# A change to a kernel

A Trainium2 kernel in raw Bass. Each change is traced through the code before it is run; then its result is given, and at the end why.

## The inputs

From the reference program:

~~~python
kernel_name = 'mk_seq_postln_d2_jaxref_r8_aa3fa8'
~~~

The reference program's inputs, by name, type and shape:

~~~text
L0_attn_x: float32 [4, 512, 128]
L0_attn_W_dkv: float32 [128, 32]
L0_attn_W_uk: float32 [32, 512]
L0_attn_W_uv: float32 [32, 512]
L0_attn_W_dq: float32 [128, 64]
L0_attn_W_uq: float32 [64, 512]
L0_attn_W_qr: float32 [64, 256]
L0_attn_W_kr: float32 [128, 32]
L0_attn_W_out: float32 [512, 128]
L0_attn_idx_wq: float32 [128, 256]
L0_attn_idx_wk: float32 [128, 64]
L0_attn_idx_w: float32 [4]
L0_attn_raw_delta: float32 [16]
L0_ffn_input_ids: int32 [2, 64]
L0_ffn_gate_w: float32 [16, 128]
L0_ffn_gate_b: float32 [16]
L0_ffn_w13: float32 [16, 128, 128]
L0_ffn_w2: float32 [16, 128, 64]
L0_ffn_w13_s: float32 [128, 128]
L0_ffn_w2_s: float32 [128, 64]
L1_attn_in_proj_w: float32 [512, 128]
L1_attn_conv_w: float32 [256, 1, 4]
L1_attn_conv_b: float32 [256]
L1_attn_x_proj_w: float32 [40, 256]
L1_attn_dt_proj_w: float32 [256, 8]
L1_attn_dt_proj_b: float32 [256]
L1_attn_A_log: float32 [256, 16]
L1_attn_D: float32 [256]
L1_attn_out_proj_w: float32 [128, 256]
L1_ffn_wg: float32 [128, 8]
L1_ffn_W: float32 [8, 128, 128]
L1_ffn_b: float32 [8, 128]
~~~

## The kernel

This version passes the check below. Parts that the changes do not touch are left out, as marked.

~~~python
from contextlib import ExitStack, contextmanager
import numpy as np
import concourse.bass as bass
from concourse import mybir
F32 = mybir.dt.float32
F16 = mybir.dt.float16
BF16 = mybir.dt.bfloat16
U32 = mybir.dt.uint32
ALU = mybir.AluOpType
ACT = mybir.ActivationFunctionType
AX = mybir.AxisListType
B, L, D = 4, 512, 128
P = 128
NT = L // P
# ... lines 15 to 23 left out
NE, INTER, TOP_E = 16, 64, 4
ROUTE = 2.5
DI, DS, DCONV, DTR = 256, 16, 4, 8
NE2 = 8
# ... lines 28 to 30 left out
ROWS_AHEAD = 4
LOG1P = (2.000000007877749, 0.6666631593507906, 0.4002485372356232, 0.2796141883332212, 0.28174657270344106)
class Signal:
    def __init__(self, sem, per, unit=1, first=0):
        self.sem, self.per, self.unit, self.first, self.k = sem, per, unit, first, 0
    def up(self):
        self.k = self.k % self.per + 1
        return self.unit
    def now(self, b):
        return self.at(b, self.k)
    def at(self, b, k):
        row, ahead = b if isinstance(b, tuple) else (b, 0)
        return row * (self.per * self.unit) + (self.first + k + ahead * self.per) * self.unit
# ... lines 44 to 49 left out
def build(nc, x, w128, w64, consts, setup_c, out, at128, at64, atc, ats):
    with ExitStack() as ctx:
        def sb(name, shape, dt=F32):
            return ctx.enter_context(nc.sbuf_tensor(name, shape, dt))
        def semaphore(name):
            return ctx.enter_context(nc.semaphore(name))
        def signal(name, per, unit=1, first=0):
            s = Signal(semaphore(name), per, unit, first)
            signals[name] = s
            return s
        signals = {}
        bank = [ctx.enter_context(nc.psum_tensor(f"bank{n}", [P, 512], F32)) for n in range(8)]
# ... lines 62 to 75 left out
        def w(name):
            return piece(W, at128, name)
# ... lines 78 to 94 left out
        one = sb("one", [P, 1])
        two = sb("two", [P, 1])
        eps = sb("eps", [P, 1])
        floor = sb("floor", [P, 1])
# ... lines 99 to 106 left out
        table = sb("table", [P, NT, 64])
        tparts = sb("tparts", [P, NT, 3, 64], BF16)
# ... lines 109 to 111 left out
        tres = score[:, :, :].rearrange("p a c -> p (a c)")[:, 0:512].rearrange("p (s n c) -> p s n c", s=2, n=NT)
# ... lines 113 to 158 left out
        XRT = sb("XRT", [P, L])
        Y2 = sb("Y2", [P, NT, D])
# ... lines 161 to 164 left out
        CB = big[:, :, :, :].rearrange("p k j t -> p (k j) t")
        SG = sb("SG", [P, 2, L])
        HT = sb("HT", [P, L])
        rt = HT[:, 0:6 * NT * NE].rearrange("p (k n e) -> p k n e", k=6, n=NT)
        req = SG[:, 1, 0:NT * NE * TOP_E].rearrange("p (n e k) -> p n e k", n=NT, e=NE)
        XP = sb("XP", [P, 2, L + DCONV - 1])
        SZ = sb("SZ", [P, 2, L])
        CV = sb("CV", [P, 2, L])
        U = sb("U", [P, 2, L])
        XD = sb("XD", [DTR + 2 * DS, L])
        CT = XD[0:NE, :]
# ... lines 176 to 179 left out
        ez, eu = big[:, 0, :, :], big[:, 1, :, :]
# ... lines 181 to 189 left out
        keep = sb("keep", [P, NT, NE2])
        gate = sb("gate", [P, NT, NE2])
        csum = sb("csum", [P, NE2])
# ... lines 193 to 198 stand in the diff
        idx_rows = nc.dram_tensor("idx_rows", [2, P * NREM], F16, kind="Internal").ap()
        comb_rows = nc.dram_tensor("comb_rows", [NE, L], F32, kind="Internal").ap()
        bc_rows = nc.dram_tensor("bc_rows", [2 * DS, L], F32, kind="Internal").ap()
# ... lines 202 to 206 left out
        hold_dve, hold_pe = semaphore("hold_vector"), semaphore("hold_tensor")
# ... lines 208 to 213 left out
        vec = signal("vector_step", PER["vec"])
        vec2 = signal("vector_step_rest", PER["vec2"])
        vec_k = signal("vector_step_keys", PER["vec_k"])
        act_s = signal("scalar_step", PER["act"])
        act_k = signal("scalar_step_keys", PER["act_k"])
        act2 = signal("scalar_step_rest", PER["act2"])
# ... lines 220 to 224 left out
        kr_sp = signal("kr_logs_ready", 1)
# ... lines 226 to 231 stand in the diff
        ix_used = signal("index_relu_used", 4 * NT)
# ... lines 233 to 280 left out
        comb_ok = signal("comb_ready", 1)
        ct_ps = signal("comb_t_in_psum", 1)
        ct_sb = signal("comb_t_in_sbuf", 1)
        ct_st = signal("comb_stored", 1, 16)
# ... lines 285 to 304 stand in the diff
        xd_sb = signal("xdbl_in_sbuf", 1)
# ... lines 306 to 325 left out
        gT_sb = signal("gates_t_in_sbuf", 1)
        bias_ps = signal("bias_in_psum", 1)
# ... lines 328 to 353 stand in the diff
            with fori(1, B - 1) as b:
# ... lines 355 to 361 left out
        def _(sp):
            def load(b):
                sp.dma_start(X[:, :, :], x[b].rearrange("(n p) d -> p n d", p=P)).then_inc(x_in.sem, x_in.up())
            def keys(b):
                for _ in range(KEY_PHASES):
                    yield
            def tiles(b, last=False):
                if not last:
                    sp.wait_ge(x_copied.sem, x_copied.at(b, 1))
                    sp.sem_inc(hold_sp, 1)
                    load(b + 1)
                for i in range(NT):
                    for _ in range(3):
                        yield
                    sp.wait_ge(idx_ok.sem, idx_ok.at(b, i + 1))
                    sp.dma_start(idx_rows[i % 2].rearrange("(q j) -> q j", j=NREM), idxh[:, :]).then_inc(idx_st.sem, idx_st.up())
                    sp.wait_ge(idx_st.sem, idx_st.at(b, i + 1))
                    of_chunk = idx_rows[i % 2].rearrange("(b c x) -> c b x", b=4, c=4)
                    for c in range(4):
                        sp.dma_start(ib[:, c, :].rearrange("p (b x) -> p b x", b=4),
                                     of_chunk[c].unsqueeze(0).to_broadcast([P, 4, 2 * P])).then_inc(ib_in[c].sem, ib_in[c].up())
                    for _ in range(TILE_PHASES - 4):
                        yield
                    if i == 0:
                        sp.wait_ge(attn_done.sem, attn_done.at(b, 0))
                    sp.wait_ge(psum_ok.sem, psum_ok.at(b, i + 1))
                    sp.wait_ge(ro_sb.sem, ro_sb.at(b, i + 1))
                    to = scr[i % 2].rearrange("(b x a) (h e) -> a b h x e", b=4, a=4, h=NH)
                    for a in range(4):
                        for bb in range(4):
                            p0 = 32 * a + 8 * bb
                            sp.dma_start(to[a, bb], RO[p0:p0 + 8, :, :]).then_inc(ro_st.sem, ro_st.up())
                    sp.wait_ge(ro_st.sem, ro_st.at(b, 16 * (i + 1)))
                    if i >= 1:
                        sp.wait_ge(on_ok.sem, on_ok.at(b, i))
                    sp.dma_start(RB[:, :, :].rearrange("p h e -> p (h e)"), scr[i % 2]).then_inc(rb_in.sem, rb_in.up())
                    yield
            def merges(b):
                for _ in range(MERGE_PHASES):
# ... lines 401 to 407 stand in the diff
                sp.wait_ge(ct_st.sem, ct_st.at(b, 1))
# ... lines 409 to 425 stand in the diff
                    for k in range(2):
                        src = bc_rows[k * DS + n:k * DS + n + 1, :].to_broadcast([P, L])
                        row_in = (b_in, c_in)[k][n % ROWS_AHEAD]
# ... lines 429 to 435 stand in the diff
# ... lines 436 to 448 left out
        def _(pe):
            mm = pe.matmul
            def turn(o, i_, k=P):
                return pe.transpose(o, i_, ident[0:k, 0:k])
# ... lines 453 to 464 left out
            def keys(b):
# ... lines 466 to 481 left out
                for i in range(NT):
                    mm(bank[0][:, i * 64:(i + 1) * 64], XT[:, i * P:(i + 1) * P], w("kv"), start=True, stop=True)
                for i in range(1, NT):
# ... lines 485 to 490 stand in the diff
                pe.sem_inc(hold_pe, 1)
                for i in range(NT):
                    m = turn(bank[1][:, i * P:(i + 1) * P], KD[:, i, :, :].rearrange("p a c -> p (a c)"))
                m.then_inc(kt_ps.sem, kt_ps.up())
                yield
            def tiles(b):
                for i in range(NT):
# ... lines 498 to 651 left out
# ... lines 652 to 657 stand in the diff
# ... lines 658 to 668 left out
            def rest(b, alone=False):
# ... lines 670 to 673 left out
                for i in range(NT):
# ... lines 675 to 714 stand in the diff
                yield
                pe.wait_ge(rT_sb.sem, rT_sb.at(b, 2))
                for k in range(2):
                    mm(bank[5 + k][:, :], w("inp")[:, k * P:(k + 1) * P], XRT[:, :], start=True, stop=True).then_inc(xz_ps.sem, xz_ps.up())
                yield
# ... lines 720 to 728 stand in the diff
                    m = mm(bank[7][0:40, :], w("xp")[:, j, :], U[:, j, :], start=(j == 0), stop=(j == 1))
# ... lines 730 to 733 left out
# ... lines 734 to 742 stand in the diff
# ... lines 743 to 750 left out
                for i in range(NT):
                    for j in range(2):
                        m = mm(bank[7][:, i * P:(i + 1) * P], YG[:, j, i * P:(i + 1) * P], w("op")[:, j, :],
# ... lines 754 to 765 stand in the diff
                    o = bank[7][:, 64 + i * NE2:64 + (i + 1) * NE2]
                    mm(o, tri_bf[:, :], mk_bf[:, i, :], start=True, stop=False)
# ... lines 768 to 772 left out
# ... lines 773 to 779 stand in the diff
                pe.sem_inc(hold_pe, 1)
# ... lines 781 to 793 stand in the diff
            for h in range(NH):
                m = mm(bank[0][0:64, h * DC:(h + 1) * DC], wh("uqT")[:, h, :], wh("ukT")[:, h, :],
# ... lines 796 to 805 left out
        def _(act):
# ... lines 807 to 813 left out
            def keys(b):
                act.wait_ge(xt_ps.sem, xt_ps.at(b, 1))
                A(XT[:, :], bank[0][:, :], ACT.Copy).then_inc(xt_sb.sem, xt_sb.up())
                yield
                for k, dst in enumerate((KI[:, :], QI[:, 0, :], QI[:, 1, :], CQ[:, :])):
                    act.wait_ge(proj_ps.sem, proj_ps.at(b, k + 1))
                    src = bank[1][0:64, :] if k == 3 else bank[1 + k][:, :]
                    A(dst, src, ACT.Copy).then_inc(proj_sb.sem, proj_sb.up())
                act.wait_ge(kv_ps.sem, kv_ps.at(b, 1))
# ... lines 823 to 828 stand in the diff
            def tiles(b):
                for i in range(NT):
# ... lines 831 to 929 left out
# ... lines 930 to 935 stand in the diff
                act.wait_ge(oT_ps.sem, oT_ps.at(b, NT))
                A(OT[:, :, :].rearrange("p a c -> p (a c)"), bank[4][:, 256:512], ACT.Copy).then_inc(oT_sb.sem, oT_sb.up())
                yield
            def norm_scale(b, k):
                act.wait_ge(var_ok.sem, var_ok.at(b, k))
                A(lnv[:, :], mv[:, :, 1], ACT.Ln, bias=eps[:, :]).then_inc(act2.sem, act2.up())
                act.wait_ge(act2.sem, act2.at(b, act2.k))
                A(rstd[:, :], lnv[:, :], ACT.Exp, scale=-0.5).then_inc(rstd_ok.sem, rstd_ok.up())
# ... lines 944 to 981 stand in the diff
                yield
                act.wait_ge(rT_ps.sem, rT_ps.at(b, 2))
                A(XRT[:, :], bank[5][:, :], ACT.Copy).then_inc(rT_sb.sem, rT_sb.up())
                yield
                for k in range(2):
                    act.wait_ge(xz_ps.sem, xz_ps.at(b, k + 1))
                    A(XP[:, k, DCONV - 1:], bank[5 + k][:, :], ACT.Copy).then_inc(xz_sb.sem, xz_sb.up())
# ... lines 989 to 1010 stand in the diff
                act.wait_ge(act2.sem, act2.now(b))
                A(dt_b, dt_a, ACT.Exp, scale=-1.0).then_inc(act2.sem, act2.up())
                act.wait_ge(act2.sem, act2.now(b))
# ... lines 1014 to 1019 stand in the diff
                for n in range(DS):
                    for j in range(2):
                        if n >= 2:
                            act.wait_ge(scan_ok.sem, scan_ok.at(b, n - 1))
                        decay = bank[2 * (n % 2) + j][:, :] if alone else dA[:, n % 2, j, :]
# ... lines 1025 to 1032 stand in the diff
                A(XRT[:, :], bank[5][:, :], ACT.Copy).then_inc(rT_sb.sem, rT_sb.up())
                yield
                act.wait_ge(pm_ok.sem, pm_ok.at(b, 1))
                A(pr[:, 1, :, :], pr[:, 0, :, :], ACT.Exp).then_inc(pe_ok.sem, pe_ok.up())
# ... lines 1037 to 1048 stand in the diff
            A(Aneg[:, :, :].rearrange("p a c -> p (a c)"), w("alog").rearrange("p a c -> p (a c)"),
              ACT.Exp).then_inc(s_seta, 1)
# ... lines 1051 to 1063 left out
        def _(pool):
            def keys(b):
                for _ in range(KEY_PHASES):
                    yield
            def tiles(b):
                pool.wait_ge(attn_done.sem, attn_done.at(b, 0))
                pool.wait_ge(x_in.sem, x_in.at(b, 1))
                pool.wait_ge(xt_ps.sem, xt_ps.at(b, 1))
                pool.sem_inc(hold_pool, 1)
                pool.tensor_copy(Y1[:, :, :], X[:, :, :]).then_inc(x_copied.sem, x_copied.up())
                for _ in range(NT * TILE_PHASES):
                    yield
            def merges(b):
                for _ in range(MERGE_PHASES):
                    yield
            def close(b):
# ... lines 1080 to 1096 stand in the diff
                        pool.wait_ge(del_ok.sem, del_ok.at(b, 1))
                        row_in = b_in[n % ROWS_AHEAD]
                        pool.wait_ge(row_in.sem, row_in.at(b, n // ROWS_AHEAD + 1))
# ... lines 1100 to 1108 left out
            rows_loop(keys, tiles, merges, close, rest, pool.Fori)
        @block.vector
# ... lines 1111 to 1116 stand in the diff
                    dve.wait_ge(ol_ps.sem, ol_ps.at(b[0], 2 * NT))
# ... lines 1118 to 1132 left out
                m.then_inc(vec_k.sem, vec_k.up())
                dve.wait_ge(vec_k.sem, vec_k.now(b))
                for k in range(2):
# ... lines 1136 to 1152 stand in the diff
                dve.wait_ge(vec.sem, vec.now(b))
                TT(dm[:, 0, :], ml[:, :], mj[:, :], ALU.subtract)
# ... lines 1155 to 1178 left out
            def tiles(b):
# ... lines 1180 to 1202 left out
                def top8(t, r):
# ... lines 1204 to 1213 left out
                    dve.wait_ge(vec.sem, vec.now(b))
                for i in range(NT):
# ... lines 1216 to 1221 stand in the diff
                    top8(i, 2)
# ... lines 1223 to 1304 left out
                    if i < NT - 1:
# ... lines 1306 to 1311 stand in the diff
                yield
            def norm_sums(b, Y):
                dve.sem_inc(hold_dve, 1)
                for i in range(NT):
                    m = dve.bn_stats(stats[:, i, :], Y[:, i, :])
                m.then_inc(vec2.sem, vec2.up())
                dve.wait_ge(vec2.sem, vec2.at(b, vec2.k))
                dve.sem_inc(hold_dve, 1)
                for i in range(NT):
                    m = dve.bn_aggr(mv[:, i, :], stats[:, i, :])
                m.then_inc(var_ok.sem, var_ok.up())
                dve.wait_ge(var_ok.sem, var_ok.at(b, var_ok.k))
# ... lines 1324 to 1329 left out
            def close(b):
# ... lines 1331 to 1334 left out
                norm_sums(b, Y1)
                dve.wait_ge(rest_done.sem, rest_done.at(b, 0))
# ... lines 1337 to 1342 stand in the diff
                dve.wait_ge(vec2.sem, vec2.now(b))
                dve.reciprocal(rt[:, 2, :, :], rt[:, 1, :, :]).then_inc(vec2.sem, vec2.up())
# ... lines 1345 to 1351 stand in the diff
                m.then_inc(vec2.sem, vec2.up())
# ... lines 1353 to 1373 left out
                STT(out=rt[:, 5, :, :], in0=rt[:, 4, :, :], scalar=ROUTE,
# ... lines 1375 to 1395 stand in the diff
                norm_sums(b, Y2)
# ... lines 1397 to 1401 left out
                for j in range(2):
# ... lines 1403 to 1406 left out
                    for k in range(1, DCONV):
                        done = cv_ok if k == DCONV - 1 else vec2
                        STT(out=CV[:, j, :], in0=XP[:, j, k:k + L], scalar=cw[:, k:k + 1], in1=CV[:, j, :],
                                 op0=ALU.mult, op1=ALU.add).then_inc(done.sem, done.up())
# ... lines 1411 to 1425 stand in the diff
                for j in range(2):
# ... lines 1427 to 1433 stand in the diff
                m.then_inc(dtx_ok.sem, dtx_ok.up())
# ... lines 1435 to 1444 left out
# ... lines 1445 to 1450 stand in the diff
                dve.wait_ge(vec2.sem, vec2.now(b))
                TT(DU[:, :, :], DEL[:, :, :], U[:, :, :], ALU.mult).then_inc(del_ok.sem, del_ok.up())
# ... lines 1453 to 1490 left out
# ... lines 1491 to 1496 stand in the diff
                norm_sums(b, Y2)
# ... lines 1498 to 1543 left out
# ... lines 1544 to 1549 stand in the diff
                dve.wait_ge(vec2.sem, vec2.now(b))
                for i in range(NT):
                    for k in range(2):
# ... lines 1553 to 1564 stand in the diff
# ... lines 1565 to 1618 left out
            dve.sem_inc(attn_done.sem, 1)
            dve.sem_inc(rest_done.sem, 1)
# ... lines 1621 to 1631 stand in the diff
        a = np.asarray(a)
        where[name] = (off, a.shape[0], a.shape[1:])
# ... lines 1634 to 1673 left out
    rows = lambda v: np.broadcast_to(v[None, :], (P, v.shape[0]))
# ... lines 1675 to 1706 left out
~~~

## The check

Each version is built for the chip and then run in the instruction-level simulator with its race detector on. The run must end, and the outputs must be finite and agree with the reference within bounds. A version can fail by a data race, a semaphore race, a deadlock, NaN or inf, wrong values, a read of memory that it has not written, or a refusal by the build. The simulator fills memory that was never written with NaN and refuses most reads of bytes that still belong to an earlier tile.

## Change 1, to the kernel above

~~~diff
--- before.py
+++ after.py
@@ -193,6 +193,7 @@
         SG_turn = (SG, G[:, :, :].rearrange("p (k n) c -> p k (n c)", k=2),
                    GT[:, 0, :, :].rearrange("p (k n) c -> p k (n c)", k=2))
         HT_turn = (HT[:, :], KI[:, :], XT[:, :])
+        GU_turn = (U[:, 0, :], U[:, 1, :], SZ[:, 0, :])
         GTs = CT[0:NE2, :]
         OUT = CV[:, :, :].rearrange("p j t -> p (j t)")[:, 0:NT * D].rearrange("p (n d) -> p n d", n=NT)
         scr = nc.dram_tensor("rows_bounce", [2, P, NH * 34], F32, kind="Internal").ap()
@@ -226,6 +227,7 @@
         kv_in = signal("kv_dup_ready", 1)
         kt_ps = signal("kt_in_psum", 1)
         kt_sb = signal("kt_in_sbuf", 1)
+        parts_k = signal("table_parts_step", 4)
         parts_ok = signal("table_parts_ready", 1)
         ix_ps = signal("index_scores_in_psum", 4 * NT)
         ix_relu = signal("index_relu_ready", 4 * NT)
@@ -285,20 +287,18 @@
         cb_sb = signal("comb_spread", 2, 16)
         ga_ps = signal("gate_in_psum", 9)
         up_ps = signal("up_in_psum", 9)
-        ga_used = signal("gate_used", 9)
+        gm_ok = signal("gate_clamped", 9)
+        gx_ok = signal("gate_in_sbuf", 9)
+        ga_used = signal("gate_times_up_ready", 9)
         sg_ok = signal("gate_sigmoid_ready", 9)
         hu_ok = signal("hidden_ready", 9)
-        ht_ok = signal("hidden_scaled", 8)
+        ht_ok = signal("gate_times_up_scaled", 8)
         y_part = signal("expert_out_part", 9)
         xz_ps = signal("xz_in_psum", 4)
         xz_sb = signal("xz_in_sbuf", 2)
-        zl_ok = signal("z_logs_ready", 2)
-        zm_ok = signal("z_log_sigmoid_ready", 2)
         ze_ok = signal("z_sigmoid_ready", 2)
         sz_ok = signal("z_gate_ready", 2)
         cv_ok = signal("conv_ready", 2)
-        ul_ok = signal("u_logs_ready", 2)
-        um_ok = signal("u_log_sigmoid_ready", 2)
         ue_ok = signal("u_sigmoid_ready", 2)
         u_ok = signal("u_ready", 2)
         xd_ps = signal("xdbl_in_psum", 1)
@@ -328,26 +328,35 @@
         e_ps = signal("top1_out_in_psum", 2 * NT)
         e_used = signal("top1_out_used", 2 * NT)
         def weave(first, second):
+            step = 0
             live = [first, second]
             while live:
                 for g in list(live):
-                    if next(g, "end") == "end":
-                        live.remove(g)
+                    for _ in range(2 if g is second and step in TWICE else 1):
+                        if g in live and next(g, "end") == "end":
+                            live.remove(g)
+                step += 1
         def both(first, second):
             while True:
                 ended = [next(g, "end") == "end" for g in (first, second)]
                 if all(ended):
                     return
                 yield
-        def turn_of(alone, p):
-            return p % 3 if alone else 0
+        def turns(alone):
+            return 3 if alone else 1
         first_bank = (5, 0, 2)
         def row_after(b):
             return (b, 1)
         def rows_loop(keys, tiles, merges, close, rest, fori):
             def attention(b, last=False):
-                yield from tiles(b)
-                yield from (merges(b) if last else both(merges(b), keys(row_after(b))))
+                tile_phases = tiles(b)
+                for _ in range(NT * TILE_PHASES - 1):
+                    next(tile_phases)
+                    yield
+                def row_end():
+                    yield from tile_phases
+                    yield from merges(b)
+                yield from (row_end() if last else both(row_end(), keys(row_after(b))))
             weave(keys(0), iter(()))
             weave(attention(0), iter(()))
             close(0)
@@ -401,7 +410,7 @@
                     yield
             def rest(b, alone=False):
                 sp.wait_ge(rest_done.sem, rest_done.at(b, 0))
-                for _ in range(ROUTE_PHASES - 1):
+                for _ in range(ROUTE_PHASES):
                     yield
                 sp.wait_ge(ct_sb.sem, ct_sb.at(b, 1))
                 sp.dma_start(comb_rows, CT[:, :]).then_inc(ct_st.sem, ct_st.up())
@@ -409,17 +418,15 @@
                 for e in range(2):
                     src = comb_rows.rearrange("(p e) t -> e p t", e=2)[e].unsqueeze(0).to_broadcast([64, NE // 2, L])
                     sp.dma_start(CB[64 * e:64 * e + 64, :, :], src).then_inc(cb_sb.sem, cb_sb.up())
-                yield
-                for _ in range(EXPERT_PHASES + NORM_PHASES + SCAN_IN_PHASES - 3):
+                for _ in range(EXPERT_PHASES - 2 + NORM_PHASES + SCAN_IN_PHASES - 4):
                     yield
                 sp.wait_ge(xd_sb.sem, xd_sb.at(b, 1))
                 sp.dma_start(bc_rows, XD[DTR:DTR + 2 * DS, :]).then_inc(xd_st.sem, xd_st.up())
                 sp.wait_ge(xd_st.sem, xd_st.at(b, 1))
                 for n in range(DS):
                     if n == ROWS_AHEAD:
-                        yield
-                        yield
-                        yield
+                        for _ in range(6):
+                            yield
                     if n >= ROWS_AHEAD:
                         sp.wait_ge(dBu_ok.sem, dBu_ok.at(b, n - ROWS_AHEAD + 1))
                         sp.wait_ge(hC_ok.sem, hC_ok.at(b, n - ROWS_AHEAD + 1))
@@ -429,7 +436,7 @@
                         sp.dma_start(BC[:, n % ROWS_AHEAD, k, :], src).then_inc(row_in.sem, row_in.up())
                     if n >= ROWS_AHEAD:
                         yield
-                for _ in range(ROWS_AHEAD + SCAN_OUT_PHASES + NORM_PHASES + TOP1_PHASES):
+                for _ in range(ROWS_AHEAD + SCAN_OUT_PHASES + NORM_PHASES + TOP1_PHASES - 1):
                     yield
                 sp.wait_ge(rest_done.sem, rest_done.at(b, 1))
                 sp.dma_start(out[b].rearrange("(n p) d -> p n d", p=P), OUT).then_inc(out_stored.sem, out_stored.up())
@@ -485,6 +492,7 @@
                     m = mm(bank[0][0:64, 256 + 32 * i:288 + 32 * i], XT[:, i * P - 64:i * P], w("kv")[:, 0:DC],
                            start=True, stop=True)
                 m.then_inc(kv_ps.sem, kv_ps.up())
+                yield
                 yield
                 pe.wait_ge(kv_in.sem, kv_in.at(b, 1))
                 pe.wait_ge(proj_sb.sem, proj_sb.at(b, 4))
@@ -652,6 +660,7 @@
                     yield
             def merges(b):
                 yield
+                yield
                 merge_turn(b, NT - 1)
                 merge_out(b, NT - 1)
                 yield
@@ -675,40 +684,39 @@
                     m = mm(bank[7][:, i * NE:(i + 1) * NE], XRT[:, i * P:(i + 1) * P], w("gate"), start=True, stop=True)
                 m.then_inc(rl_ps.sem, rl_ps.up())
                 yield
-                pe.wait_ge(comb_ok.sem, comb_ok.at(b, 1))
-                pe.sem_inc(hold_pe, 1)
-                for i in range(NT):
-                    m = turn(bank[7][0:NE, i * P:(i + 1) * P], rt[:, 5, i, :])
-                m.then_inc(ct_ps.sem, ct_ps.up())
-                yield
-                def second(p):
-                    free = ht_ok if p < 8 else hu_ok
-                    pe.wait_ge(free.sem, free.at(b, p + 1))
-                    kk = P if p < 8 else 64
-                    wt = w("w2")[:, p, :] if p < 8 else w("w2s")[0:64, :]
+                T, lag = turns(alone), 1 + alone
+                def second(k):
+                    pe.wait_ge(hu_ok.sem, hu_ok.at(b, k + 1))
+                    kk = P if k >= 1 else 64
+                    wt = w("w2")[:, k - 1, :] if k >= 1 else w("w2s")[0:64, :]
                     pe.sem_inc(hold_pe, 1)
                     for i in range(NT):
-                        m = mm(bank[7][:, i * P:(i + 1) * P], HT_turn[turn_of(alone, p)][0:kk, i * P:(i + 1) * P], wt,
-                               start=(p == 0 and i == 0), stop=(p == 8), skip_group_check=True)
+                        m = mm(bank[7][:, i * P:(i + 1) * P], HT_turn[k % T][0:kk, i * P:(i + 1) * P], wt,
+                               start=(k == 0 and i == 0), stop=(k == 8), skip_group_check=True)
                     m.then_inc(y_part.sem, y_part.up())
-                for p in range(9):
-                    pe.wait_ge(ct_sb.sem, ct_sb.at(b, 1))
-                    if p >= 1 + 2 * alone:
-                        pe.wait_ge(ga_used.sem, ga_used.at(b, p - 2 * alone))
-                    rows = P if p < 8 else 64
-                    k0 = first_bank[turn_of(alone, p)]
-                    wg = w("w1g")[:, p, :] if p < 8 else w("w1sg")
-                    wu = w("w1u")[:, p, :] if p < 8 else w("w1su")
+                for k in range(9):
+                    if k >= T:
+                        pe.wait_ge(ga_used.sem, ga_used.at(b, k - T + 1))
+                    rows = P if k >= 1 else 64
+                    k0 = first_bank[k % T]
+                    wg = w("w1g")[:, k - 1, :] if k >= 1 else w("w1sg")
+                    wu = w("w1u")[:, k - 1, :] if k >= 1 else w("w1su")
                     mm(bank[k0][0:rows, :], wg, XRT[:, :], start=True, stop=True).then_inc(ga_ps.sem, ga_ps.up())
-                    if p >= 1 + 2 * alone:
-                        pe.wait_ge(hu_ok.sem, hu_ok.at(b, p - 2 * alone))
                     mm(bank[k0 + 1][0:rows, :], wu, XRT[:, :], start=True, stop=True).then_inc(up_ps.sem, up_ps.up())
                     yield
-                    if p >= 1 + alone:
-                        second(p - 1 - alone)
-                    yield
-                for p in range(8 - alone, 9):
-                    second(p)
+                    if k == 0:
+                        pe.wait_ge(comb_ok.sem, comb_ok.at(b, 1))
+                        pe.sem_inc(hold_pe, 1)
+                        for i in range(NT):
+                            m = turn(bank[7][0:NE, i * P:(i + 1) * P], rt[:, 5, i, :])
+                        m.then_inc(ct_ps.sem, ct_ps.up())
+                    if k == lag:
+                        pe.wait_ge(ct_sb.sem, ct_sb.at(b, 1))
+                    if k >= lag:
+                        second(k - lag)
+                    yield
+                for k in range(9 - lag, 9):
+                    second(k)
                 yield
                 yield
                 turn_rows(b, 2)
@@ -720,9 +728,8 @@
                 for k in range(2, 4):
                     pe.wait_ge(xz_sb.sem, xz_sb.at(b, k - 1))
                     mm(bank[3 + k][:, :], w("inp")[:, k * P:(k + 1) * P], XRT[:, :], start=True, stop=True).then_inc(xz_ps.sem, xz_ps.up())
-                yield
-                yield
-                yield
+                for _ in range(3):
+                    yield
                 pe.wait_ge(u_ok.sem, u_ok.at(b, 2))
                 pe.sem_inc(hold_pe, 1)
                 for j in range(2):
@@ -734,9 +741,8 @@
                 pe.sem_inc(hold_pe, 1)
                 for j in range(2):
                     mm(bank[5 + j][:, :], w("dtw")[0:DTR, j * P:(j + 1) * P], XD[0:DTR, :], start=True, stop=True).then_inc(dt_ps.sem, dt_ps.up())
-                yield
-                yield
-                yield
+                for _ in range(5):
+                    yield
                 for n in range(DS + 1):
                     if n == 1:
                         pe.wait_ge(dtx_ok.sem, dtx_ok.at(b, 1))
@@ -754,12 +760,18 @@
                                start=(j == 0), stop=(j == 1))
                 m.then_inc(op_ps.sem, op_ps.up())
                 yield
+                yield
                 turn_rows(b, 3)
                 pe.wait_ge(rT_sb.sem, rT_sb.at(b, 3))
                 for i in range(NT):
                     m = mm(bank[7][:, i * NE2:(i + 1) * NE2], XRT[:, i * P:(i + 1) * P], w("wg"), start=True, stop=True)
                 m.then_inc(rl_ps.sem, rl_ps.up())
                 yield
+                def top1_out(i):
+                    for k in range(2):
+                        mm(bank[TOP1_BANKS[i][k]][:, :], XRT[:, i * P:(i + 1) * P], w("ew")[:, k * 512:(k + 1) * 512],
+                           start=True, stop=True).then_inc(e_ps.sem, e_ps.up())
+                top1_out(0)
                 yield
                 pe.wait_ge(mk_ok.sem, mk_ok.at(b, 1))
                 for i in range(NT):
@@ -773,7 +785,7 @@
                 pe.wait_ge(gate_ok.sem, gate_ok.at(b, 1))
                 pe.sem_inc(hold_pe, 1)
                 for i in range(NT):
-                    m = turn(bank[5][0:NE2, i * P:(i + 1) * P], gate[:, i, :])
+                    m = turn(bank[7][0:NE2, i * P:(i + 1) * P], gate[:, i, :])
                 m.then_inc(gT_ps.sem, gT_ps.up())
                 yield
                 pe.wait_ge(gT_sb.sem, gT_sb.at(b, 1))
@@ -781,13 +793,19 @@
                 for i in range(NT):
                     m = mm(bank[7][:, i * P:(i + 1) * P], GTs[:, i * P:(i + 1) * P], w("eb")[0:NE2, :], start=True, stop=True)
                 m.then_inc(bias_ps.sem, bias_ps.up())
-                for i in range(NT):
-                    for k in range(2):
-                        if i >= 1:
-                            pe.wait_ge(e_used.sem, e_used.at(b, 2 * i + k - 1))
-                        mm(bank[5 + k][:, :], XRT[:, i * P:(i + 1) * P], w("ew")[:, k * 512:(k + 1) * 512],
-                                     start=True, stop=True).then_inc(e_ps.sem, e_ps.up())
-                    yield
+                yield
+                top1_out(1)
+                yield
+                pe.wait_ge(e_used.sem, e_used.at(b, 2))
+                pe.sem_inc(hold_pe, 1)
+                top1_out(2)
+                pe.wait_ge(e_used.sem, e_used.at(b, 4))
+                pe.sem_inc(hold_pe, 1)
+                yield
+                pe.wait_ge(e_used.sem, e_used.at(b, 5))
+                pe.sem_inc(hold_pe, 1)
+                top1_out(3)
+                yield
                 yield
                 yield
             pe.wait_ge(s_load, 64)
@@ -823,6 +841,7 @@
                 kr = bank[0][:, 0:256].rearrange("p (n c) -> p n c", n=NT)[:, :, 32:64]
                 softplus_logs(b, act_k, kr, [kr_e[:, s, :, :] for s in range(3)], kr_sp)
                 yield
+                yield
                 act.wait_ge(kt_ps.sem, kt_ps.at(b, 1))
                 A(KT[:, :], bank[1][:, :], ACT.Copy).then_inc(kt_sb.sem, kt_sb.up())
                 yield
@@ -930,6 +949,7 @@
                     A(RO[:, :, 0:DC], bank[1][:, 0:256].rearrange("p (x c) -> p x c", x=8), ACT.Copy).then_inc(ro_sb.sem, ro_sb.up())
                     yield
             def merges(b):
+                yield
                 act.wait_ge(dm_ok.sem, dm_ok.at(b, NT))
                 A(em[:, :, :], dm[:, :, :], ACT.Exp, scale=SCALE).then_inc(em_ok.sem, em_ok.up())
                 yield
@@ -944,38 +964,48 @@
             def close(b):
                 norm_scale(b, 1)
             def rest(b, alone=False):
-                def sigmoid_logs(src, dst, done):
-                    A(dst, src, ACT.Abs).then_inc(act2.sem, act2.up())
-                    act.wait_ge(act2.sem, act2.now(b))
-                    A(dst, dst, ACT.Exp, scale=-1.0).then_inc(act2.sem, act2.up())
-                    act.wait_ge(act2.sem, act2.now(b))
-                    A(dst, dst, ACT.Ln, bias=one[:, :][0:dst.shape[0], :]).then_inc(done.sem, done.up())
-                def sigmoid_of(src, dst):
+                def clamped(src, dst, done):
                     low = floor[:, :][0:dst.shape[0], :]
-                    A(dst, src, ACT.Relu, bias=low).then_inc(act2.sem, act2.up())
-                    act.wait_ge(act2.sem, act2.now(b))
+                    A(dst, src, ACT.Relu, bias=low).then_inc(done.sem, done.up())
+                def sigmoid_logs(dst):
+                    low = floor[:, :][0:dst.shape[0], :]
                     A(dst, dst, ACT.Exp, scale=-1.0, bias=low).then_inc(act2.sem, act2.up())
                     act.wait_ge(act2.sem, act2.now(b))
                     A(dst, dst, ACT.Ln, bias=one[:, :][0:dst.shape[0], :]).then_inc(act2.sem, act2.up())
                     act.wait_ge(act2.sem, act2.now(b))
+                def sigmoid(src, logs, dst, done):
+                    clamped(src, logs, act2)
+                    act.wait_ge(act2.sem, act2.now(b))
+                    sigmoid_logs(logs)
+                    A(dst, logs, ACT.Exp, scale=-1.0).then_inc(done.sem, done.up())
                 act.wait_ge(rest_done.sem, rest_done.at(b, 0))
                 act.wait_ge(rT_ps.sem, rT_ps.at(b, 1))
                 A(XRT[:, :], bank[5][:, :], ACT.Copy).then_inc(rT_sb.sem, rT_sb.up())
                 act.wait_ge(rl_ps.sem, rl_ps.at(b, 1))
                 A(rt[:, 0, :, :], bank[7][:, 0:NT * NE].rearrange("p (n e) -> p n e", n=NT), ACT.Exp, scale=-1.0).then_inc(rl_e.sem, rl_e.up())
                 yield
-                act.wait_ge(ct_ps.sem, ct_ps.at(b, 1))
-                A(CT[:, :], bank[7][0:NE, :], ACT.Copy).then_inc(ct_sb.sem, ct_sb.up())
-                yield
-                for p in range(9):
-                    rows = P if p < 8 else 64
-                    SGp, k0 = SG_turn[turn_of(alone, p)], first_bank[turn_of(alone, p)]
-                    act.wait_ge(ga_ps.sem, ga_ps.at(b, p + 1))
-                    sigmoid_of(bank[k0][0:rows, :], SGp[0:rows, 0, :])
-                    if p >= 1 + 2 * alone:
-                        act.wait_ge(ht_ok.sem, ht_ok.at(b, p - 2 * alone))
-                    A(SGp[0:rows, 1, :], SGp[0:rows, 0, :], ACT.Exp, scale=-1.0).then_inc(sg_ok.sem, sg_ok.up())
-                    yield
+                T = turns(alone)
+                for k in range(9):
+                    rows = P if k >= 1 else 64
+                    SGk, k0 = SG_turn[k % T], first_bank[k % T]
+                    act.wait_ge(ga_ps.sem, ga_ps.at(b, k + 1))
+                    if k >= T:
+                        act.wait_ge(sg_ok.sem, sg_ok.at(b, k - T + 1))
+                    clamped(bank[k0][0:rows, :], SGk[0:rows, 0, :], gm_ok)
+                    if k >= 3:
+                        act.wait_ge(hu_ok.sem, hu_ok.at(b, k - 2))
+                    A(GU_turn[k % 3][0:rows, :], bank[k0][0:rows, :], ACT.Copy).then_inc(gx_ok.sem, gx_ok.up())
+                    yield
+                    act.wait_ge(gm_ok.sem, gm_ok.at(b, k + 1))
+                    sigmoid_logs(SGk[0:rows, 0, :])
+                    if k == 0:
+                        act.wait_ge(comb_ok.sem, comb_ok.at(b, 1))
+                    if k >= T:
+                        act.wait_ge(hu_ok.sem, hu_ok.at(b, k - T + 1))
+                    A(SGk[0:rows, 1, :], SGk[0:rows, 0, :], ACT.Exp, scale=-1.0).then_inc(sg_ok.sem, sg_ok.up())
+                    if k == 0:
+                        act.wait_ge(ct_ps.sem, ct_ps.at(b, 1))
+                        A(CT[:, :], bank[7][0:NE, :], ACT.Copy).then_inc(ct_sb.sem, ct_sb.up())
                     yield
                 yield
                 norm_scale(b, 2)
@@ -989,22 +1019,16 @@
                 yield
                 for k in range(2):
                     act.wait_ge(xz_ps.sem, xz_ps.at(b, k + 3))
-                    sigmoid_logs(bank[5 + k][:, :], ez[:, k, :], zl_ok)
+                    sigmoid(bank[5 + k][:, :], ez[:, k, :], SZ[:, k, :], ze_ok)
                 yield
                 for j in range(2):
                     act.wait_ge(cv_ok.sem, cv_ok.at(b, j + 1))
-                    sigmoid_logs(CV[:, j, :], eu[:, j, :], ul_ok)
-                yield
-                for k in range(2):
-                    act.wait_ge(zm_ok.sem, zm_ok.at(b, k + 1))
-                    A(SZ[:, k, :], ez[:, k, :], ACT.Exp).then_inc(ze_ok.sem, ze_ok.up())
-                yield
-                for j in range(2):
-                    act.wait_ge(um_ok.sem, um_ok.at(b, j + 1))
-                    A(U[:, j, :], eu[:, j, :], ACT.Exp).then_inc(ue_ok.sem, ue_ok.up())
+                    sigmoid(CV[:, j, :], eu[:, j, :], U[:, j, :], ue_ok)
+                yield
                 yield
                 act.wait_ge(xd_ps.sem, xd_ps.at(b, 1))
                 A(XD[:, :], bank[7][0:40, :], ACT.Copy).then_inc(xd_sb.sem, xd_sb.up())
+                yield
                 yield
                 act.wait_ge(dtx_ok.sem, dtx_ok.at(b, 1))
                 A(dt_a, dt_x, ACT.Abs).then_inc(act2.sem, act2.up())
@@ -1014,6 +1038,7 @@
                 A(dt_c, dt_b, ACT.Ln, bias=two[:, :]).then_inc(act2.sem, act2.up())
                 act.wait_ge(act2.sem, act2.now(b))
                 A(dt_c, dt_c, ACT.Exp, scale=-1.0).then_inc(dt_sp.sem, dt_sp.up())
+                yield
                 yield
                 yield
                 act.wait_ge(del_ok.sem, del_ok.at(b, 1))
@@ -1025,8 +1050,8 @@
                         A(decay, DEL[:, j, :], ACT.Exp, scale=Aneg[:, j, n:n + 1]).then_inc(dA_ok.sem, dA_ok.up())
                     if n >= 1:
                         yield
-                yield
-                yield
+                for _ in range(4):
+                    yield
                 norm_scale(b, 3)
                 yield
                 act.wait_ge(rT_ps.sem, rT_ps.at(b, 3))
@@ -1037,12 +1062,13 @@
                 yield
                 yield
                 act.wait_ge(gT_ps.sem, gT_ps.at(b, 1))
-                A(GTs[:, :], bank[5][0:NE2, :], ACT.Copy).then_inc(gT_sb.sem, gT_sb.up())
-                yield
-                for i in range(NT):
-                    yield
-                norm_scale(b, 4)
-                yield
+                A(GTs[:, :], bank[7][0:NE2, :], ACT.Copy).then_inc(gT_sb.sem, gT_sb.up())
+                yield
+                yield
+                for i in range(NT):
+                    if i == NT - 1:
+                        norm_scale(b, 4)
+                    yield
                 yield
             act.wait_ge(s_load, 64)
             A(dl[:, 0, :], w("rawd"), ACT.Exp, scale=-1.0).then_inc(s_seta, 1)
@@ -1080,17 +1106,16 @@
                 pass
             def rest(b, alone=False):
                 pool.wait_ge(rest_done.sem, rest_done.at(b, 0))
-                for _ in range(ROUTE_PHASES + 1):
-                    yield
-                for p in range(8):
-                    pool.wait_ge(hu_ok.sem, hu_ok.at(b, p + 1))
-                    if p >= 1 + 2 * alone:
-                        pool.wait_ge(y_part.sem, y_part.at(b, p - 2 * alone))
+                for _ in range(ROUTE_PHASES + 2):
+                    yield
+                for k in range(1, 9):
+                    pool.wait_ge(ga_used.sem, ga_used.at(b, k + 1))
                     pool.wait_ge(cb_sb.sem, cb_sb.at(b, 2))
-                    pool.tensor_tensor(HT_turn[turn_of(alone, p)], SG_turn[turn_of(alone, p)][:, 1, :], CB[:, p, :], ALU.mult).then_inc(ht_ok.sem, ht_ok.up())
-                    yield
-                    yield
-                for _ in range(EXPERT_PHASES - 17 + NORM_PHASES + SCAN_IN_PHASES):
+                    GUk = GU_turn[k % 3]
+                    pool.tensor_tensor(GUk, GUk, CB[:, k - 1, :], ALU.mult).then_inc(ht_ok.sem, ht_ok.up())
+                    yield
+                    yield
+                for _ in range(EXPERT_PHASES - 18 + NORM_PHASES + SCAN_IN_PHASES):
                     yield
                 for n in range(DS):
                     if alone:
@@ -1111,6 +1136,7 @@
         def _(dve):
             TT, TS, STT, CP = dve.tensor_tensor, dve.tensor_scalar, dve.scalar_tensor_tensor, dve.tensor_copy
             def keys(b):
+                yield
                 yield
                 yield
                 if isinstance(b, tuple):
@@ -1136,17 +1162,19 @@
                     TT(KD[:, :, k, DC:DC + HALF], krot[:, 0, :, 0:HALF], krot[:, 1, :, HALF:DR], ALU.subtract)
                     m = TT(KD[:, :, k, DC + HALF:64], krot[:, 0, :, HALF:DR], krot[:, 1, :, 0:HALF], ALU.add)
                 m.then_inc(kv_in.sem, kv_in.up())
-                CP(tparts[:, :, 0, :], table[:, :, :]).then_inc(vec_k.sem, vec_k.up())
-                dve.wait_ge(vec_k.sem, vec_k.now(b))
-                TT(tres[:, 0, :, :], table[:, :, :], tparts[:, :, 0, :], ALU.subtract).then_inc(vec_k.sem, vec_k.up())
-                dve.wait_ge(vec_k.sem, vec_k.now(b))
-                CP(tparts[:, :, 1, :], tres[:, 0, :, :]).then_inc(vec_k.sem, vec_k.up())
-                dve.wait_ge(vec_k.sem, vec_k.now(b))
-                TT(tres[:, 1, :, :], tres[:, 0, :, :], tparts[:, :, 1, :], ALU.subtract).then_inc(vec_k.sem, vec_k.up())
-                dve.wait_ge(vec_k.sem, vec_k.now(b))
+                yield
+            def split_table(b):
+                dve.wait_ge(kv_in.sem, kv_in.at(b, 1))
+                CP(tparts[:, :, 0, :], table[:, :, :]).then_inc(parts_k.sem, parts_k.up())
+                dve.wait_ge(parts_k.sem, parts_k.now(b))
+                TT(tres[:, 0, :, :], table[:, :, :], tparts[:, :, 0, :], ALU.subtract).then_inc(parts_k.sem, parts_k.up())
+                dve.wait_ge(parts_k.sem, parts_k.now(b))
+                CP(tparts[:, :, 1, :], tres[:, 0, :, :]).then_inc(parts_k.sem, parts_k.up())
+                dve.wait_ge(parts_k.sem, parts_k.now(b))
+                TT(tres[:, 1, :, :], tres[:, 0, :, :], tparts[:, :, 1, :], ALU.subtract).then_inc(parts_k.sem, parts_k.up())
+                dve.wait_ge(parts_k.sem, parts_k.now(b))
                 CP(tparts[:, :, 2, :], tres[:, 1, :, :]).then_inc(parts_ok.sem, parts_ok.up())
                 dve.wait_ge(parts_ok.sem, parts_ok.now(b))
-                yield
             def merge_a(b, i):
                 dve.wait_ge(rb_in.sem, rb_in.at(b, i + 1))
                 TT(mj[:, :], ml[:, :], RB[:, :, 32], ALU.max).then_inc(vec.sem, vec.up())
@@ -1216,6 +1244,7 @@
                     W0 = first_width(i)
                     c0 = 96 - W0
                     if i == 0:
+                        split_table(b)
                         index_sum(0)
                         top8(0, 0)
                         top8(0, 1)
@@ -1306,6 +1335,7 @@
                         top8(i + 1, 1)
                     yield
             def merges(b):
+                yield
                 merge_a(b, NT - 1)
                 yield
                 merge_b(b, NT - 1)
@@ -1337,6 +1367,7 @@
                 norm_rows(b, Y1, 1, XR, attn_done)
             def rest(b, alone=False):
                 dve.wait_ge(s_later, 16)
+                yield
                 dve.wait_ge(rest_done.sem, rest_done.at(b, 0))
                 dve.wait_ge(rl_e.sem, rl_e.at(b, 1))
                 TS(rt[:, 1, :, :], rt[:, 0, :, :], 1.0, None, ALU.add).then_inc(vec2.sem, vec2.up())
@@ -1345,7 +1376,6 @@
                 dve.wait_ge(vec2.sem, vec2.now(b))
                 TT(rt[:, 3, :, :], rt[:, 2, :, :], w("gb").unsqueeze(1).to_broadcast([P, NT, NE]), ALU.add).then_inc(vec2.sem, vec2.up())
                 dve.wait_ge(vec2.sem, vec2.now(b))
-                yield
                 dve.sem_inc(hold_dve, 1)
                 for i in range(NT):
                     m = dve.max(r8[:, i, :], rt[:, 3, i, :])
@@ -1375,21 +1405,32 @@
                          in1=rs[:, 1, :].unsqueeze(2).to_broadcast([P, NT, NE]), op0=ALU.mult, op1=ALU.mult).then_inc(comb_ok.sem, comb_ok.up())
                 dve.wait_ge(comb_ok.sem, comb_ok.now(b))
                 yield
-                yield
-                for p in range(9):
-                    rows = P if p < 8 else 64
-                    SGp, k0 = SG_turn[turn_of(alone, p)], first_bank[turn_of(alone, p)]
-                    yield
-                    dve.wait_ge(sg_ok.sem, sg_ok.at(b, p + 1))
-                    TT(SGp[0:rows, 1, :], SGp[0:rows, 1, :], bank[k0][0:rows, :], ALU.mult).then_inc(ga_used.sem, ga_used.up())
-                    dve.wait_ge(ga_used.sem, ga_used.now(b))
-                    dve.wait_ge(up_ps.sem, up_ps.at(b, p + 1))
-                    if p == 8:
-                        dve.wait_ge(y_part.sem, y_part.at(b, 8 - 2 * alone))
-                    dst = SGp[:, 1, :] if p < 8 else HT_turn[turn_of(alone, p)][0:rows, :]
-                    TT(dst, SGp[0:rows, 1, :], bank[k0 + 1][0:rows, :], ALU.mult).then_inc(hu_ok.sem, hu_ok.up())
-                    dve.wait_ge(hu_ok.sem, hu_ok.now(b))
-                    yield
+                T, lag = turns(alone), 1 + alone
+                def hidden(k):
+                    rows = P if k >= 1 else 64
+                    dve.wait_ge(sg_ok.sem, sg_ok.at(b, k + 1))
+                    if k >= 1:
+                        dve.wait_ge(ht_ok.sem, ht_ok.at(b, k))
+                    else:
+                        dve.wait_ge(ct_ps.sem, ct_ps.at(b, 1))
+                        dve.wait_ge(ga_used.sem, ga_used.at(b, 1))
+                    if k >= T:
+                        dve.wait_ge(y_part.sem, y_part.at(b, k - T + 1))
+                    TT(HT_turn[k % T][0:rows, :], SG_turn[k % T][0:rows, 1, :], GU_turn[k % 3][0:rows, :],
+                       ALU.mult).then_inc(hu_ok.sem, hu_ok.up())
+                for k in range(9):
+                    rows, k0 = P if k >= 1 else 64, first_bank[k % T]
+                    if k >= lag:
+                        hidden(k - lag)
+                    if k >= 1:
+                        yield
+                    dve.wait_ge(gx_ok.sem, gx_ok.at(b, k + 1))
+                    dve.wait_ge(up_ps.sem, up_ps.at(b, k + 1))
+                    TT(GU_turn[k % 3][0:rows, :], GU_turn[k % 3][0:rows, :], bank[k0 + 1][0:rows, :], ALU.mult).then_inc(ga_used.sem, ga_used.up())
+                    yield
+                for k in range(9 - lag, 9):
+                    hidden(k)
+                yield
                 dve.wait_ge(y_part.sem, y_part.at(b, 9))
                 TT(Y2[:, :, :], bank[7][:, :].rearrange("p (n d) -> p n d", n=NT), XR[:, :, :], ALU.add).then_inc(vec2.sem, vec2.up())
                 dve.wait_ge(vec2.sem, vec2.now(b))
@@ -1411,15 +1452,6 @@
                         dve.wait_ge(done.sem, done.now(b))
                 yield
                 for j in range(2):
-                    dve.wait_ge(zl_ok.sem, zl_ok.at(b, j + 1))
-                    STT(out=ez[:, j, :], in0=bank[5 + j][:, :], scalar=0.0, in1=ez[:, j, :],
-                                   op0=ALU.min, op1=ALU.subtract).then_inc(zm_ok.sem, zm_ok.up())
-                yield
-                for j in range(2):
-                    dve.wait_ge(ul_ok.sem, ul_ok.at(b, j + 1))
-                    STT(out=eu[:, j, :], in0=CV[:, j, :], scalar=0.0, in1=eu[:, j, :],
-                                   op0=ALU.min, op1=ALU.subtract).then_inc(um_ok.sem, um_ok.up())
-                for j in range(2):
                     dve.wait_ge(ze_ok.sem, ze_ok.at(b, j + 1))
                     TT(SZ[:, j, :], SZ[:, j, :], bank[5 + j][:, :], ALU.mult).then_inc(sz_ok.sem, sz_ok.up())
                 yield
@@ -1427,7 +1459,8 @@
                     dve.wait_ge(ue_ok.sem, ue_ok.at(b, j + 1))
                     TT(U[:, j, :], U[:, j, :], CV[:, j, :], ALU.mult).then_inc(u_ok.sem, u_ok.up())
                     dve.wait_ge(u_ok.sem, u_ok.now(b))
-                yield
+                for _ in range(3):
+                    yield
                 for j in range(2):
                     dve.wait_ge(dt_ps.sem, dt_ps.at(b, j + 1))
                     m = TS(dt_x[:, j, :], bank[5 + j][:, :], dtb2[:, j:j + 1], None, ALU.add)
@@ -1445,6 +1478,7 @@
                 for c in LOG1P[3:0:-1]:
                     STT(out=dt_b, in0=dt_b, scalar=c, in1=dt_c, op0=ALU.add, op1=ALU.mult).then_inc(vec2.sem, vec2.up())
                     dve.wait_ge(vec2.sem, vec2.now(b))
+                yield
                 STT(out=dt_b, in0=dt_b, scalar=LOG1P[0], in1=dt_a, op0=ALU.add, op1=ALU.mult).then_inc(vec2.sem, vec2.up())
                 dve.wait_ge(vec2.sem, vec2.now(b))
                 STT(out=DEL[:, :, :], in0=dt_x, scalar=0.0, in1=dt_b, op0=ALU.max, op1=ALU.add).then_inc(vec2.sem, vec2.up())
@@ -1491,6 +1525,7 @@
                 TT(YG[:, :, :], CV[:, :, :], SZ[:, :, :], ALU.mult).then_inc(yg_ok.sem, yg_ok.up())
                 dve.wait_ge(yg_ok.sem, yg_ok.now(b))
                 yield
+                yield
                 dve.wait_ge(op_ps.sem, op_ps.at(b, 1))
                 TT(Y2[:, :, :], bank[7][:, :].rearrange("p (n d) -> p n d", n=NT), XR[:, :, :], ALU.add).then_inc(vec2.sem, vec2.up())
                 dve.wait_ge(vec2.sem, vec2.now(b))
@@ -1544,6 +1579,7 @@
                 dve.wait_ge(vec2.sem, vec2.now(b))
                 CP(cum_bf[:, :], cum[:, :]).then_inc(vec2.sem, vec2.up())
                 dve.wait_ge(vec2.sem, vec2.now(b))
+                yield
                 yield
                 dve.wait_ge(bias_ps.sem, bias_ps.at(b, 1))
                 TT(Y2[:, :, :], bank[7][:, :].rearrange("p (n d) -> p n d", n=NT), XR[:, :, :], ALU.add).then_inc(vec2.sem, vec2.up())
@@ -1553,12 +1589,12 @@
                         dve.wait_ge(e_ps.sem, e_ps.at(b, 2 * i + k + 1))
                         for e in range(4):
                             done = e_used if e == 3 else vec2
-                            STT(out=Y2[:, i, :], in0=bank[5 + k][:, e * P:(e + 1) * P], scalar=gate[:, i, 4 * k + e:4 * k + e + 1],
+                            STT(out=Y2[:, i, :], in0=bank[TOP1_BANKS[i][k]][:, e * P:(e + 1) * P], scalar=gate[:, i, 4 * k + e:4 * k + e + 1],
                                 in1=Y2[:, i, :], op0=ALU.mult, op1=ALU.add).then_inc(done.sem, done.up())
                             dve.wait_ge(done.sem, done.now(b))
-                    yield
-                norm_sums(b, Y2)
-                yield
+                    if i == NT - 1:
+                        norm_sums(b, Y2)
+                    yield
                 norm_rows(b, Y2, 4, OUT, rest_done)
                 yield
             for t in (QBD[:, :, :, :, :], PBD[:, :, :, :, :], XP[:, :, :]):
@@ -1621,11 +1657,13 @@
             rows_loop(keys, tiles, merges, close, rest, dve.Fori)
         for name, s in signals.items():
             assert s.k == s.per, f"{name} rises {s.k} times in a batch row, not {s.per}"
-PER = {"vec": 85, "vec2": 70, "vec_k": 6, "act": 8, "act2": 42, "act_k": 2}
+PER = {"vec": 85, "vec2": 70, "vec_k": 2, "act": 8, "act2": 37, "act_k": 2}
 SET_SIN = 5
 SET_VEC = 11
-KEY_PHASES, TILE_PHASES, MERGE_PHASES = 3, 14, 2
-ROUTE_PHASES, EXPERT_PHASES, NORM_PHASES, SCAN_IN_PHASES, SCAN_OUT_PHASES, TOP1_PHASES = 2, 19, 1, 9, 1, 10
+KEY_PHASES, TILE_PHASES, MERGE_PHASES = 4, 14, 3
+ROUTE_PHASES, EXPERT_PHASES, NORM_PHASES, SCAN_IN_PHASES, SCAN_OUT_PHASES, TOP1_PHASES = 2, 18, 2, 10, 3, 8
+TWICE = (33, 39, 56)
+TOP1_BANKS = ((5, 6), (2, 3), (5, 6), (7, 5))
 def pack(pieces, rows):
     where, cols, off = {}, [], 0
     for name, a in pieces.items():
~~~

### Trace

1. The diff in order:
- `GU_turn` names `U[:,0]`, `U[:,1]`, `SZ[:,0]`. New signals are `parts_k`, `gm_ok`, `gx_ok`; `zl/zm/ul/um` go.
- `weave` runs the second generator twice at steps in `TWICE`; `attention` starts `keys(b+1)` one phase earlier.
- SP: yield counts only.
- PE: yields; expert order with the shared expert as k=0; `top1_out` over `TOP1_BANKS`; gate transpose moves from bank 5 to bank 7.
- ACT: clamp, copy to GU and logs are split; `sigmoid` for z and u; `norm_scale(b, 4)` moves.
- Pool: scales GU instead of SG.
- DVE: `split_table` moves to `tiles`; GU product and `hidden` replace the old pair; z/u minimum steps go; `norm_sums` moves.
- Constants: `PER`, phase counts, `TWICE`, banks.

2. Do the `PER` counts hold? Old `act2` is 42. Nine `sigmoid_of` calls took 3 each (27) and four `sigmoid_logs` took 2 each (8), leaving 7. New: 9 × 2 = 18 and four `sigmoid` × 3 = 12, giving 37, the constant. `vec_k` loses CP, TT, CP, TT: 6 − 4 = 2. `parts_k` rises 4. `gm_ok`, `gx_ok`, `ga_used`, `sg_ok`, `hu_ok`, `y_part` rise 9, and `ht_ok` rises 8. The closing assert holds.

3. Expert loop, woven (T=1, lag=1), trip 0. PE writes banks 5 and 6. ACT clamps bank 5 into `SG[:,0]` and copies it to `U[:,0]`. DVE waits `gx_ok` 1 and `up_ps` 1 and multiplies by bank 6. These now overlap routing, whose scratch `rt` lies in `HT` and `req` in `SG[:,1]`. Is either overwritten early? `SG[:,1]` is written only after `act.wait_ge(comb_ok.sem, comb_ok.at(b, 1))`, and `HT` only after DVE waits `ct_ps` 1, so PE has read `rt[:,5]`. `SG[:,0]` is under neither printed alias.

4. Trip 1: PE waits `ga_used` 1 before banks 5/6. That follows the DVE read of bank 6 and `gx_ok` 1, the later of ACT's two reads of bank 5; the Trainium skill's PSUM page calls ScalarE's queue strict FIFO. `hidden(0)` waits `sg_ok` 1, `ct_ps` 1, `ga_used` 1. `second(0)` waits `ct_sb` 1 (ACT has read bank 7) and `hu_ok` 1, then starts bank 7 with start only at i=0; columns of i=1..3 find cleared bits and overwrite.

5. Trip 4: ACT waits `sg_ok` 4 to refill `SG[:,0]` and `hu_ok` 2 to refill `GU_turn[1]`, whose old value hidden(1) read. It waits `hu_ok` 4 for `SG[:,1]`. Pool waits `ga_used` 5; hidden(4) waits `ht_ok` 4 and `y_part` 4, so PE has finished reading HT. Last: hidden(8) waits `ht_ok` 8 and `y_part` 8; `second(8)` waits `hu_ok` 9.

6. Could these waits form a cycle? By rest segment: PE matmul and ACT copy of k at 2k+1, DVE product at 2k+2, ACT sigmoid at 2k+2, hidden(k) at 2k+3, second(k) at 2k+4 for k below 8 and second(8) at 19, Pool scale k at 2k+2. Each wait names an earlier segment or an acyclic item of the same one. Example: ACT's `hu_ok` k at 2k+2 needs hidden(k−1) at 2k+1. Segment 2 has `comb_ok` (DVE, 1), then `ct_ps`, `ct_sb`, then SP. No cycle.

7. Alone (T=3, lag=2): banks (5,6), (0,1), (2,3). Trip 3 of PE waits `ga_used` 1; ACT trip 3 waits `sg_ok` 1 and `hu_ok` 1; hidden(3) waits `y_part` 1. The two hiddens 7 and 8 come after the loop, and `y_part` 5 and 6 are in reach by then. Slots match.

8. GU bytes: who held U and SZ before? The previous row's readers precede `rest_done`, which ACT waits for. Later, `sigmoid` rewrites SZ and U after the y_part 9 chain through the norm. DVE's new operands keep at most one PSUM input; Pool's are SBUF.

9. z and u: Relu(x+floor), then Exp(−that+floor), gives exp of the clamped −x; Ln with bias one, then Exp(−) gives the sigmoid into SZ or U. DVE still waits `ze_ok` and `ue_ok`. Banks 5/6 are refilled for dt after `u_ok` 2, which follows the SZ product on DVE. Rounding is that of the expert path.

10. Phase totals: 2+18+2+10+16+3+2+8 = 61, old 2+19+1+9+16+1+1+10 = 59. Scan start moves 31 to 32. Pool: 4+16+0+12 = 32. SP reaches n=4 after 2+24+6 = 32. DVE loses one before y_part and gains two before the scan, then one after YG, one before bias, less one: +2. PE agrees.

11. Top-1 banks. From PE's last yields, bias is segment 55 and top1_out(1), (2), (3) are 56, 57, 58. With two earlier doublings they run at steps 54, 55, 56. Attention owns banks 1 to 3 while woven. Does the next `keys` collide with banks 2 and 3? It starts at step 55 with bank 0 and projects into 1, 2, 3 at step 56. PE passes `e_used` 4 at step 55, after DVE's last read of banks 2 and 3. That closes the later side. The earlier side, tile 3's last reads of banks 2 and 3 before step 54, lies in lines left out.

12. top1_out(2) waits `e_used` 2 for banks 5/6. top1_out(3) waits `e_used` 5: i=2,k=0 has left bank 5, and the bias sum left bank 7 earlier on DVE. top1_out(0) writes bank 5 after `rT_sb` 3. DVE's i=1 needs only `e_ps` 4 from step 54, so PE's wait at step 55 is met. At step 56 DVE's i=3 needs `e_ps` 8, after PE's `e_used` 5 from i=2.

13. Gate transpose in bank 7: could logits or counts there still be read? `gate_ok` precedes it, and bias overwrites bank 7 afterwards on `gT_sb` alone, which added no DVE order. `gT_sb` now also orders ACT's bank 7 read.

14. `split_table`: `tres` lies in `score`. It runs before `index_sum(0)` on DVE and ends with a wait on `parts_ok`, so scores land afterwards. `table` is rewritten only by the next `keys`, late in the row.

15. Earlier `keys`: XT, bank 0 and bank 1 are reused one phase nearer the last tile. PE's guards there are in lines left out; DVE's `ol_ps` wait at 2*NT is printed.

16. No printed step yields a failure. The riskiest access is `top1_out(1)` into banks 2 and 3 during attention; its exit is closed by `pe.wait_ge(e_used.sem, e_used.at(b, 4))`, its entry is unprinted. A pass is forecast, with a PSUM race as the main alternative.

Verdict before the run: it passes the check (chance of passing: 75 in 100).

### Result

The version passed the check. It also gave the right result on a Trainium2 chip.

## Why change 1 passed

A near version failed with a data race:

~~~text
RaceCondition: Single-core race (core 0)
WRITE(SG) without proper synchronization with prior op READ(SG) which is Activation instruction #203, but this WRITE is only synchronized with Activation instructions through #202.
Prior Instruction I-9249 : ACT Activation wait:S[comb_ready]>=R[Activation_Activation_fori_fori_9132_i_snap_9135] out=[dt.float32@SG_set+512:[[1024, 64], [1, 512]]] in=[dt.float32@SG_set:[[1024, 64], [1, 512]], 0, -1, 0] func=ActivationFunctionType.Exp  update:S[gate_sigmoid_ready]++1
[cut]
~~~

From that version to this one:

~~~diff
--- before.py
+++ after.py
@@ -990,4 +990,6 @@
                     SGk, k0 = SG_turn[k % T], first_bank[k % T]
                     act.wait_ge(ga_ps.sem, ga_ps.at(b, k + 1))
+                    if k >= T:
+                        act.wait_ge(sg_ok.sem, sg_ok.at(b, k - T + 1))
                     clamped(bank[k0][0:rows, :], SGk[0:rows, 0, :], gm_ok)
                     if k >= 3:
~~~

The easiest place to break is `SG[:,0]` in ACT's expert loop. With T=1, trip k's `clamped` overwrites the half that trip k−1's last `ACT.Exp` reads while writing `SG[:,1]`.

The earlier kernel covered this through other engines: `ga_ps` needed `ga_used`, which DVE raised only after `sg_ok`. Here `ga_used` comes from the GU product, which needs only `gx_ok` and `up_ps`. `gx_ok` rises on a copy issued before that Exp, so `ga_ps` no longer says that the Exp has finished.

What replaces the chain is `act.wait_ge(sg_ok.sem, sg_ok.at(b, k - T + 1))`: trip 1 waits for 1, trip 4 for 4. In the alone pass T=3, so trip 3 waits for 1.

The near version lacks exactly these two lines. Its message names the read: I-9249, waiting on `comb_ready`, 64 rows in, raising `gate_sigmoid_ready`, which is the k=0 Exp. The write is not named; likely it is the k=1 clamp. It was ordered only through #202, likely the `ACT.Ln` before that Exp, whose `act2` ACT had waited for.

The deciding rule comes from the message: a write after an earlier activation's read on the same engine needs a wait that reaches the reader, or an explicit drain. The PSUM page calls ScalarE's queue strict FIFO, which the checker did not accept as that order. Whether the near version harms a chip was not run.

The trace in hindsight. The forecast was right. Step 5 decided it: it gave `sg_ok` 4 as the wait before `SG[:,0]` is refilled in trip 4, and step 7 gave `sg_ok` 1 for trip 3 alone. Neither said that the reader is ACT's own Exp, nor that the old `ga_used` chain no longer covered it; step 16 called `top1_out(1)` riskiest instead.

Steps 11 and 15 rested on left-out lines for the entry to banks 2 and 3 and for the earlier `keys`; the passing run settles both in the simulator.

To carry over. When a product is moved ahead of an activation and its semaphore no longer implies that activation's completion, recheck each reuse of the activation's input buffer, even where reader and next writer share one engine.
